# A change to a kernel

A Trainium2 kernel in raw Bass. Each change is traced through the code before it is run; then its result is given, and at the end why.

## The inputs

The reference program's inputs, by name, type and shape:

~~~text
x: float32 [4, 256, 256]
itok_BxS_13_99985: int32 [4, 256]
ctx_2048: float32 [4, 256, 256]
L0_attn_W_in: float32 [1344, 256]
L0_attn_conv_w: float32 [768, 4]
L0_attn_dt_bias: float32 [64]
L0_attn_A_log: float32 [64]
L0_attn_D: float32 [64]
L0_attn_norm_w: float32 [512]
L0_attn_W_out: float32 [256, 512]
L0_ffn_conv_w: float32 [256, 2]
L0_ffn_Wq: float32 [256, 128]
L0_ffn_Wk: float32 [256, 128]
L0_ffn_Wv: float32 [256, 256]
L0_ffn_Wg: float32 [256, 256]
L0_ffn_router_w: float32 [16, 16, 2]
L0_ffn_Wout: float32 [256, 256]
~~~

## The kernel

This version passes the check below. Parts that the changes do not touch are left out, as marked.

~~~python
from contextlib import ExitStack
import concourse.bass as bass
from concourse import mybir
ALU = mybir.AluOpType
ACT = mybir.ActivationFunctionType
F32 = mybir.dt.float32
I32 = mybir.dt.int32
BF16 = mybir.dt.bfloat16
AX_X = mybir.AxisListType.X
P = 128
B, L, D = 4, 256, 256
C = L // P
KD = D // P
HID, H, PH, N = 512, 64, 8, 128
MZ = HID // P
MX = (HID + 2 * N) // P
WIN = HID + MX * P + P
E = 4
VOCAB = 12500
EPS = 1e-5
QH, QK, QV = 16, 8, 16
DK, DV = 128, 256
PAIR_AT = [sum(B - d for d in range(lag)) for lag in range(B)]
NPAIR = sum(B - d for d in range(B))
LEVELS = [(128, 32), (32, 8), (8, 2), (2, 1)]
NL = len(LEVELS)
QUARTER = P // 4
SRC = [(lv, i) for lv in range(NL - 1) for i in range(1, 4)]
NS = len(SRC)
SEAM = NS + NL
NSLOT = SEAM + 1
EARLY = 8
BY_POOL = 4
USES = [NL, NL + 1]
NU = sum(USES)
SUMMED = [n - NL + 1 for n in USES]
NTERM = NU + C
# ... lines 38 to 64 left out
def decoder_layer(nc, t, out):
    ctx = ExitStack()
    with ctx:
        def sb(name, shape, dt=F32):
            return ctx.enter_context(nc.sbuf_tensor(name, shape, dt))
        def sem(name):
            return ctx.enter_context(nc.semaphore(name))
        PS = ctx.enter_context(nc.psum_tensor("PS", [P, 8, 512], F32))
# ... lines 73 to 84 left out
        w3 = sb("w3", [P, KD, 2 * DK + 2 * DV])
# ... lines 86 to 89 left out
        mask = sb("mask", [P, E, B * L], BF16)
        st = sb("st", [P, B * C, 6])
        mv = sb("mv", [P, B * C, 2])
        ve = sb("ve", [P, B * C])
        rs = sb("rs", [P, B * C])
        mhalf = sb("mhalf", [P, B * C])
        ones = sb("ones", [P, 1])
        avec = sb("avec", [P, 1])
        zT_all = sb("zT_all", [P, MZ, B * L])
        xs_all = sb("xs_all", [P, B * C, HID])
        cb_all = sb("cb_all", [P, B, C + 1, P])
        dtok_all = sb("dtok_all", [P, B * C, P])
        ARENA = 28100
        arena = sb("arena", [P, ARENA])
        def places(region, at, *shapes):
            views = []
            for shape in shapes:
                size = 1
                for n in shape:
                    size *= n
                assert at + size <= region.shape[1]
                v = region[:, at:at + size]
                names = "abcde"[:len(shape)]
                if len(shape) > 1:
                    v = v.rearrange(f"p ({' '.join(names)}) -> p {' '.join(names)}",
                                    **dict(zip(names[1:], shape[1:])))
                views.append(v)
                at += size
            return views
# ... lines 119 to 121 left out
        CHUNKS = B * NSLOT * C * H + C * NS * HID
        cbm, junk, xsd, srcx, coefd, yzT, sq, cbd, ms, rms, term = places(
            arena, CHUNKS, (C, NL + 1, P), (C, P), (C, HID), (HID,), (C, H), (C, MZ, P), (C, MZ, P),
            (C,), (C,), (C,), (NTERM, HID))
        h_sb, ids_f, ge_f, w_in = places(arena, CHUNKS, (2, C, D), (B * L,), (3, B * L // 2), (KD, WIN))
        ids = ids_f.bitcast(I32)
        ge = ge_f.bitcast(BF16)
        (h2, hm, st2, mv2, ve2, rs2, st3, mv3, ve3, rs3, q_all, k_all, v_all, g_all, delta, rwd, h3, sg, p,
         h3_prev, cacc, xc3, qk, ra, rb, vr, prod, pv, wl, eq, ind, th, cnt, sc, mu, var, rsh, nwt, osq) = places(
            arena, 0, (2, D), (E, KD, L), (2, 6), (2, 2), (2,), (2,), (2, 6), (2, 2), (2,), (2,),
            (C * B, DK), (C * B, DK), (C * B, DV), (C * B, DV), (C * B, QH), (DV,), (2, D), (KD, L), (KD, L),
            (C * 3, KD, P), (2, KD, P), (2, KD, P), (2, 2 * DK), (2, 2 * DK), (2, 2 * DK), (2, DV),
            (C, NPAIR * DK), (C, NPAIR * DV), (C, NPAIR * QH), (C, NPAIR * QH), (C, B * QH), (C, B * QH),
            (C, B * QH), (C, B * QH), (C, B * QH), (C, B * QH), (C, B * QH), (C, B * QH), (C, B * DV))
        assert 2 * D + E * KD * L + 64 <= 2 * NSLOT * C * H
        pm, ogT = places(zT_all.rearrange("p m t -> p (m t)"), 0, (E, KD, L), (C, B, KD, P))
        oc, og = places(xs_all.rearrange("p i n -> p (i n)"), 0, (C, B * DV), (C, B * DV))
        OUT_BANKS = ((2, 7), (3, 4))
        def after(b, per, k):
            return per * (b + 1) + k
        def before(b, per, k):
            return per * b + k
        sems = {}
        def counted(name, per):
            sems[name] = (sem(name), per)
            return sems[name][0]
        in_x = [sem(f"in_x{c}") for c in range(C)]
        in_ident, in_dt, in_w1, in_small, in_const, in_ids, in_late = (sem(n) for n in
            ("in_ident", "in_dt", "in_w1", "in_small", "in_const", "in_ids", "in_late"))
        v_setup = sem("v_setup")
        pool_setup = sem("pool_setup")
        w_out_ready = sem("w_out_ready")
        var_ready, rstd_ready = sem("var_ready"), sem("rstd_ready")
        h_ready = counted("h_ready", 2)
        hT_ps = counted("hT_ps", 2)
        hT_sb = counted("hT_sb", 2)
        xbc_ps = counted("xbc_ps", 3)
        z_ps = counted("z_ps", 1)
# ... lines 160 to 194 left out
        rs2_ready = counted("rs2_ready", 1)
        h2_ready = counted("h2_ready", 1)
# ... lines 197 to 203 left out
        x2_ready = counted("x2_ready", 1)
        set3 = sem("set3")
        ln3 = counted("ln3", 5)
# ... lines 207 to 212 left out
        xc3_ready = counted("xc3_ready", 1)
        pr_ps = counted("pr_ps", 2)
        pr_sb = counted("pr_sb", 3)
        rot_parts = counted("rot_parts", 3)
        rot_ready = counted("rot_ready", 2)
        dl_ready = counted("dl_ready", 2)
        th_ready, prod0_ready, wl_ready, pv_pool, pv_far = (sem(n) for n in
            ("th_ready", "prod0_ready", "wl_ready", "pv_pool", "pv_far"))
        chain3 = sem("chain3")
        oc_ready, osq_ready, ocg_ready, og_ready = (sem(n) for n in
            ("oc_ready", "osq_ready", "ocg_ready", "og_ready"))
        ogT_ps, ogT_sb, o3_ps, out_ready = (sem(n) for n in ("ogT_ps", "ogT_sb", "o3_ps", "out_ready"))
        stored = sem("stored")
        def prev_slot(j):
            return j + (j // 2 if isinstance(j, int) else 0)
        def two_positions(i):
            return slice(2 * i * DV, (2 * i + 2) * DV)
        def passes(eng, body):
            body(0, first=True, last=False)
            with eng.Fori(1, B - 1) as b:
                body(b, first=False, last=False)
            body(B - 1, first=False, last=True)
        def tok(ap, b):
            return ap[..., bass.ts(b, L)]
        def heads(ap):
            return ap.rearrange("p (h d) -> p h d", d=PH)
        def over_head(ap):
            return ap.unsqueeze(2).broadcast_to([P, H, PH])
        def levels_of(c):
            return [*range(NL)] if c == 0 else ["seam", *range(NL)]
        def by_block(ap, lv):
            par, blk = LEVELS[lv]
            return ap.rearrange("p (q i r) -> p i q r", i=4, r=blk)
        def product_bank(u):
            return 4 + (u % 2 if u > 1 else 1 - u)
        def terms(c):
            at = sum(USES[:c]) + c
            return [*range(at, at + USES[c] + 1)]
        block = ctx.enter_context(nc.Block())
        @block.sync
        def _(sp):
            for c in range(C):
                sp.dma_start(x_all[:, c * B:(c + 1) * B, :], t["x"][:, c * P:(c + 1) * P, :].rearrange("b p d -> p b d"))\
                    .then_inc(in_x[c], 16)
            sp.dma_start(ident[:, :], t["ident"]).then_inc(in_ident, 16)
            w_in_dram = t["w_in"].rearrange("(k p) n -> p k n", p=P)
            sp.dma_start(w_in[:, :, WIN - P:], w_in_dram[:, :, WIN - P:]).then_inc(in_dt, 16)
            sp.dma_start(dt_bias[:, :], t["dt_bias"]).then_inc(in_dt, 16)
            sp.dma_start(a_log[:, :], t["a_log"]).then_inc(in_dt, 16)
            sp.dma_start(sign[:, :], t["sign"]).then_inc(in_dt, 16)
            sp.dma_start(w_in[:, :, 0:WIN - P], w_in_dram[:, :, 0:WIN - P]).then_inc(in_w1, 16)
            sp.dma_start(conv_w[:, :, :], t["conv_w"].rearrange("(m p) k -> p m k", p=P)).then_inc(in_w1, 16)
            sp.dma_start(norm_w[:, :], t["norm_w"].rearrange("(m p) -> p m", p=P), allow_slow_non_contiguous=True).then_inc(in_small, 16)
            sp.dma_start(d_bc[:, :], t["d"].partition_broadcast(P)).then_inc(in_small, 16)
            sp.dma_start(w_out[:, :, :], t["w_out"].rearrange("(m p) n -> p m n", p=P)).then_inc(in_small, 16)
            sp.dma_start(decay_m[:, :, :], t["decay_masks"].rearrange("p (s j) -> p s j", j=P)).then_inc(in_const, 16)
            sp.dma_start(cb_m[:, :, :], t["cb_masks"].rearrange("p (s j) -> p s j", j=P)).then_inc(in_const, 16)
            for c in range(C):
                sp.dma_start(ids[:, c * B * P:(c + 1) * B * P].rearrange("p (b t) -> p b t", b=B),
                             t["ids"][:, c * P:(c + 1) * P].partition_broadcast(P)).then_inc(in_ids, 16)
            sp.dma_start(ctxw[:, :, :, :], t["ctxT"].rearrange("e (k p) n -> p e k n", p=P)).then_inc(in_late, 16)
            sp.dma_start(w3[:, :, :], t["w3"].rearrange("(k p) n -> p k n", p=P)).then_inc(in_late, 16)
            sp.dma_start(conv3_w[:, :, :], t["conv3_w"].rearrange("(k p) w -> p k w", p=P)).then_inc(in_late, 16)
            sp.dma_start(rw[:, :, :, :], t["router_w"].partition_broadcast(P)).then_inc(in_late, 16)
            sp.dma_start(w_out3[:, :, :], t["w_out3"].rearrange("(k p) n -> p k n", p=P)).then_inc(in_late, 16)
            sp.dma_start(rot[:, :, :, :], t["rot"].rearrange("p (i s d) -> p i s d", i=C * B, s=2)).then_inc(in_late, 16)
            for c in range(C):
                for i in range(2):
                    sp.wait_ge(out_ready, 2 * c + i + 1)
                    slots = slice(c * B + 2 * i, c * B + 2 * i + 2)
                    sp.dma_start(out[2 * i:2 * i + 2, c * P:(c + 1) * P, :].rearrange("b p d -> p b d"),
                                 x_all[:, slots, :]).then_inc(stored, 16)
            sp.wait_ge(stored, 16 * 2 * C)
        @block.tensor
        def _(pe):
# ... lines 288 to 308 left out
            def xbc_product(b):
                for q in range(MX // 2):
                    pe.wait_ge(taps, before(b, 18, 6 * q + 6))
                    for m in range(2):
                        for k in range(KD):
                            col = HID + (2 * q + m) * P
                            mm = pe.matmul(PS[:, 2 + q, m * L:(m + 1) * L], w_in[:, k, col:col + P],
                                           hT_all[:, k, bass.ts(b, L)], start=(k == 0), stop=(k == KD - 1))
                    mm.then_inc(xbc_ps, 1)
            def z_product(b):
                pe.wait_ge(z_sb, before(b, 1, 1))
                for m in range(MZ):
                    for k in range(KD):
                        mm = pe.matmul(PS[:, m // 2, (m % 2) * L:(m % 2 + 1) * L], w_in[:, k, m * P:(m + 1) * P],
                                       hT_all[:, k, bass.ts(b, L)], start=(k == 0), stop=(k == KD - 1))
                mm.then_inc(z_ps, 1)
            def by_token(b):
                pe.wait_ge(tok_sb, before(b, 3, 3))
                pe.wait_ge(dtok_sb, 1)
                for c in range(C):
                    pe.wait_ge(xc_ready, after(b, 3, 2 + c))
                    for m in range(MZ):
                        mm = pe.transpose(PS[:, 7 - c, m * P:(m + 1) * P], xc[:, m, c * P:(c + 1) * P], ident[:, :])
                    mm.then_inc(tok_ps, 1)
                for s, (cj, ci) in enumerate(((0, 0), (1, 1), (0, 1))):
                    mm = pe.matmul(PS[:, 5, s * P:(s + 1) * P], xc[:, MZ, cj * P:(cj + 1) * P],
                                   xc[:, MZ + 1, ci * P:(ci + 1) * P], start=True, stop=True)
                mm.then_inc(tok_ps, 1)
# ... lines 337 to 351 left out
            def exponents(b):
                pe.wait_ge(ex_sb, before(b, 2, 2))
                EX = PS[:, 0:4, :].rearrange("p a (s c h) -> p (a s) c h", c=C, h=H)
# ... lines 355 to 363 left out
            def product(b, c, u, lv):
# ... lines 365 to 375 left out
                else:
                    pe.wait_ge(src0_ready, after(b, 4, 2 * c + (2 if lv else 1)))
                    if lv:
                        pe.wait_ge(src1_ready, after(b, C, c + 1))
# ... lines 380 to 384 left out
            def sum_terms(b, c):
                pe.wait_ge(p_taken, after(b, NU, sum(USES[:c + 1])))
                pe.wait_ge(summed, after(b, sum(SUMMED), sum(SUMMED[:c + 1])))
                pe.wait_ge(yz_ready, after(b, C, c) if c else before(b, C, C))
                mine = [(terms(c)[0], "own")] + [(terms(c)[1 + j], levels_of(c)[j]) for j in range(SUMMED[c], USES[c])]
                for m in range(MZ):
# ... lines 391 to 397 left out
            def project(b, c):
                pe.wait_ge(yz_ready, after(b, C, c + 1))
                pe.wait_ge(x1_ready, after(b, C, c) if c else before(b, C, C))
                for m in range(MZ):
                    pe.matmul(PS[:, 7, 0:D], yzT[:, c, m, :], w_out[:, m, :], start=(m == 0), stop=(m == MZ - 1))
            def square_sum(b, c):
                pe.wait_ge(sq_ready, after(b, C, c + 1))
                for m in range(MZ):
                    mm = pe.matmul(PS[:, 7, D:D + 1], sq[:, c, m, :], ones[:, :], start=(m == 0), stop=(m == MZ - 1))
                mm.then_inc(o1_ps, 1)
            def expert_transpose(j):
                pe.wait_ge(hm_ready, before(j, 1, 1))
                pe.wait_ge(h2_ready, after(j, 1, 1))
                for c in range(C):
                    for k in range(KD):
                        mm = pe.transpose(PS[:, 0, k * L + c * P:k * L + (c + 1) * P],
                                          h2[:, c, k * P:(k + 1) * P], ident[:, :])
                mm.then_inc(h2T_ps, 1)
# ... lines 416 to 444 left out
            def up(b, m):
                pe.wait_ge(hm_ready, after(b, 1, 1))
                pe.wait_ge(p_ready, before(b, 1, 1))
                for e in range(E):
                    for k in range(KD):
                        mm = pe.matmul(PS[:, 1, m * L:(m + 1) * L], ctxw[:, e, k, m * P:(m + 1) * P],
                                       hm[:, e, k, :], start=(e == 0 and k == 0), stop=(e == E - 1 and k == KD - 1))
                if m == KD - 1:
                    mm.then_inc(s_ps, 1)
            def down(b):
                pe.wait_ge(pm_ready, after(b, 1, 1))
                pe.wait_ge(pm_far_ready, after(b, 1, 1))
                pe.wait_ge(x2_ready, before(b, 1, 1))
                for c in range(C):
                    for e in range(E):
                        for k in range(KD):
                            mm = pe.matmul(PS[:, 2, c * D:(c + 1) * D], pm[:, e, k, c * P:(c + 1) * P],
                                           ctxw[:, e, k, :], start=(e == 0 and k == 0), stop=(e == E - 1 and k == KD - 1))
                mm.then_inc(y2_ps, 1)
            def retention_transpose(b):
                pe.wait_ge(h3T_sb, before(b, 1, 1))
                pe.wait_ge(h3_ready, after(b, 1, 1))
                for c in range(2):
                    for k in range(KD):
                        mm = pe.transpose(PS[:, 3, (c * KD + k) * P:(c * KD + k + 1) * P],
                                          h3[:, c, k * P:(k + 1) * P], ident[:, :])
                mm.then_inc(h3T_ps, 1)
            def retention_project(b, slots=(0, 1)):
                pe.wait_ge(xc3_ready, after(b, 1, 1))
                pe.wait_ge(pr_sb, before(b, 3, 3))
                for c in slots:
                    for k in range(KD):
                        pe.matmul(PS[:, 4 + c, :], xc3[:, c, k, :], w3[:, k, 0:2 * DK + DV],
                                  start=(k == 0), stop=(k == KD - 1))
                    for k in range(KD):
                        mm = pe.matmul(PS[:, 6, c * DV:(c + 1) * DV], xc3[:, c, k, :],
                                       w3[:, k, 2 * DK + DV:], start=(k == 0), stop=(k == KD - 1))
                    mm.then_inc(pr_ps, 1)
            def experts(b, first, last):
                up(b, 0)
                if first:
                    sum_terms(B - 1, 1)
                else:
                    retention_transpose(b - 1)
                up(b, 1)
                if not first:
                    retention_project(b - 1, (0,) if last else (0, 1))
                if not last:
                    expert_transpose(b + 1)
                if first:
                    project(B - 1, 1)
                    square_sum(B - 1, 1)
                down(b)
                if last:
                    retention_project(b - 1, (1,))
            passes(pe, experts)
            retention_transpose(B - 1)
            retention_project(B - 1)
            pe.wait_ge(x2_ready, after(B - 1, 1, 1))
            for c in range(C):
                for i in range(2):
                    pe.wait_ge(og_ready, 2 * c + i + 1)
                    if c:
                        pe.wait_ge(ogT_sb, i + 1)
# ... lines 509 to 524 left out
        def _(act):
# ... lines 526 to 541 left out
            act.wait_ge(sp_act, 2)
            act.activation(sp2[:, :], sp1[:, :], ACT.Exp, scale=-1.0).then_inc(sp_act, 1)
            act.activation(avec[:, :], a_log[:, :], ACT.Exp).then_inc(sp_act, 1)
            act.wait_ge(sp_act, 3)
            act.activation(sp1[:, :], sp2[:, :], ACT.Ln, bias=1.0).then_inc(sp_act, 1)
            act.preload_act_table_set("silu_and_others")
            act.wait_ge(in_w1, 32)
            def copy_by_token(b):
                for c in range(C):
                    act.wait_ge(tok_ps, after(b, 3, c + 1))
                    act.wait_ge(in_w1, 32)
                    act.activation(xs_all[:, b * C + c, :], PS[:, 7 - c, :], ACT.Copy).then_inc(tok_sb, 1)
                act.wait_ge(tok_ps, after(b, 3, 3))
                act.wait_ge(in_w1, 32)
                act.activation(cb_all[:, b, :, :], PS[:, 5, 0:3 * P].rearrange("p (s i) -> p s i", i=P), ACT.Copy)\
                   .then_inc(tok_sb, 1)
# ... lines 558 to 582 left out
            EX = PS[:, 0:4, :].rearrange("p a (s c h) -> p (a s) (c h)", c=C, h=H)
            def decays(b):
                ex = ex_all[:, b, :, :, :].rearrange("p s c h -> p s (c h)")
                act.wait_ge(ex_ps, after(b, 2, 1))
                act.wait_ge(in_w1, 32)
                act.activation(ex[:, 0:EARLY], EX[:, 0:EARLY], ACT.Exp).then_inc(ex_sb, 1)
                act.wait_ge(ex_ps, after(b, 2, 2))
                act.wait_ge(in_w1, 32)
                act.activation(ex[:, EARLY:NSLOT], EX[:, EARLY:NSLOT], ACT.Exp).then_inc(ex_sb, 1)
            def squares(b, c):
                act.wait_ge(o1_ps, before(b, C, c + 1))
                act.wait_ge(yz_ready, after(b, C, c + 1))
                act.activation(sq[:, c, :, :], yzT[:, c, :, :], ACT.Square).then_inc(sq_ready, 1)
            def seam_copy(b):
                act.wait_ge(p_taken, before(b, NU, USES[0] + 1))
                act.wait_ge(in_w1, 32)
                act.activation(cbm[:, 1, NL, :], cb_all[:, b, C, :], ACT.Copy).then_inc(seam_ready, 1)
            def diagonal(b, c):
                act.wait_ge(coef_ready, before(b, C, c + 1))
                act.wait_ge(diag_ready, after(b, C, c + 1))
                act.activation(junk[:, c, :], junk[:, c, :], ACT.Copy, accum_out=cbd[:, c:c + 1]).then_inc(diag_sum, 1)
            def chunks(b, first, last):
                seam_copy(b)
                if not first:
                    squares(b - 1, 1)
                if not last:
                    decays(b + 1)
                diagonal(b, 1)
                squares(b, 0)
                if not last:
                    diagonal(b + 1, 0)
# ... lines 614 to 619 left out
            def expert_silu(b):
                act.wait_ge(p_ready, before(b, 1, 1))
                act.wait_ge(s_ps, after(b, 1, 1))
                act.activation(sg[:, :, :], PS[:, 1, :].rearrange("p (k t) -> p k t", k=KD), ACT.Silu)\
                   .then_inc(sg_ready, 1)
            def retention_silu(j):
                act.wait_ge(pr_ps, before(j, 2, 2))
                act.wait_ge(conv3, after(j, 2, 2))
                act.activation(xc3[:, :, :, :], cacc[:, :, :, :], ACT.Silu).then_inc(xc3_ready, 1)
                act.wait_ge(in_late, 96)
                act.activation(h3_prev[:, prev_slot(j) + 1, :, :],
                               PS[:, 3, KD * P:].rearrange("p (k t) -> p k t", k=KD), ACT.Copy).then_inc(h3T_sb, 1)
            def retention_parts(j):
                act.wait_ge(rot_ready, before(j, 2, 2))
                act.wait_ge(pr_ps, after(j, 2, 2))
                act.activation(qk[:, :, 0:DK], PS[:, 4:6, 0:DK], ACT.Silu)
                act.activation(qk[:, :, DK:2 * DK], PS[:, 4:6, DK:2 * DK], ACT.Copy).then_inc(pr_sb, 1)
                act.activation(v_all[:, bass.ds(2 * j, 2), :], PS[:, 4:6, 2 * DK:2 * DK + DV], ACT.Copy)\
                   .then_inc(pr_sb, 1)
                act.activation(g_all[:, bass.ds(2 * j, 2), :], PS[:, 6, :].rearrange("p (i n) -> p i n", i=2), ACT.Silu)\
                   .then_inc(pr_sb, 1)
            def scores(c):
                act.wait_ge(dl_ready, after(2 * c + 1, 2, 2))
                act.activation(th[:, c, :], delta[:, c * B:(c + 1) * B, :].rearrange("p b h -> p (b h)"), ACT.Tanh,
                               scale=0.5).then_inc(th_ready, 1)
            def head_squares(c):
                for i in range(2):
                    act.wait_ge(oc_ready, 2 * c + i + 1)
                    act.activation(osq[:, c, two_positions(i)], oc[:, c, two_positions(i)], ACT.Square).then_inc(osq_ready, 1)
            def copy_ogT(c):
                for i in range(2):
                    act.wait_ge(ogT_ps, 2 * c + i + 1)
                    act.activation(ogT[:, c, 2 * i:2 * i + 2, :, :].rearrange("p b k t -> p (b k t)"), PS[:, i, :],
                                   ACT.Copy).then_inc(ogT_sb, 1)
            def experts(b, first, last):
                if not first:
                    retention_silu(b - 1)
                expert_silu(b)
                if last:
                    scores(0)
                if not first:
                    retention_parts(b - 1)
            passes(act, experts)
            retention_silu(B - 1)
            head_squares(0)
            retention_parts(B - 1)
            scores(1)
            copy_ogT(0)
            head_squares(1)
            copy_ogT(1)
        @block.gpsimd
        def _(pool):
            for name in ("cbm_ready", "src0_ready", "summed", "diag_ready", "rms_ready", "rs2_ready", "rs3_ready", "pm_far_ready",
                         "rot_parts", "rot_ready"):
                pool.sem_inc(*sems[name])
            pool.memset(mhalf[:, :], -0.5).then_inc(pool_setup, 1)
            pool.wait_ge(var_ready, 1)
            pool.wait_ge(pool_setup, 1)
            pool.tensor_tensor(rs[:, :], ve[:, :], mhalf[:, :], ALU.pow).then_inc(rstd_ready, 1)
            pool.wait_ge(in_ids, 32)
            per = VOCAB // E
            for i in range(E - 1):
                pool.tensor_scalar(ge[:, i, :], ids, float(per * (i + 1)), None, ALU.is_ge).then_inc(pool_setup, 1)
            pool.wait_ge(pool_setup, E)
            pool.tensor_scalar(mask[:, 0, :], ge[:, 0, :], -1.0, 1.0, ALU.mult, ALU.add)
            for i in range(1, E - 1):
                pool.tensor_tensor(mask[:, i, :], ge[:, i - 1, :], ge[:, i, :], ALU.subtract)
# ... lines 687 to 703 left out
            def first_sources(b, c):
                pool.wait_ge(ex_sb, after(b, 2, 1))
                pool.wait_ge(xsd_ready, after(b, C, c + 1))
                pool.wait_ge(in_const, 32)
                for s in range(BY_POOL):
                    ins = pool.tensor_tensor(heads(src[:, c, s, :]), heads(xsd[:, c, :]),
                                             over_head(ex_all[:, b, s, c, :]), ALU.mult)
                    if s in (2, BY_POOL - 1):
                        ins.then_inc(src0_ready, 1)
            def add_term(b, c, j):
                own, n = terms(c)[0], sum(SUMMED[:c]) + j
                if j:
                    pool.wait_ge(summed, after(b, sum(SUMMED), n))
                else:
                    pool.wait_ge(own_ready, after(b, C, c + 1))
                pool.wait_ge(p_taken, after(b, NU, sum(USES[:c]) + j + 1))
                pool.tensor_tensor(term[:, own, :], term[:, own, :], term[:, terms(c)[1 + j], :], ALU.add)\
                    .then_inc(summed, 1)
            def inverse_rms(b, c):
                pool.wait_ge(ms_ready, after(b, C, c + 1))
                pool.tensor_tensor(rms[:, c:c + 1], ms[:, c:c + 1], mhalf[:, 0:1], ALU.pow).then_inc(rms_ready, 1)
            def expert_rstd(b):
                pool.wait_ge(ln2, after(b, 5, 5))
                pool.tensor_tensor(rs2[:, :], ve2[:, :], mhalf[:, 0:2], ALU.pow).then_inc(rs2_ready, 1)
            def chunks(b, first, last):
                for c in range(C):
# ... lines 730 to 748 left out
            def retention_rstd(j):
                pool.wait_ge(ln3, after(j, 5, 5))
                pool.tensor_tensor(rs3[:, :], ve3[:, :], mhalf[:, 0:2], ALU.pow).then_inc(rs3_ready, 1)
            def mask_products(j):
                pool.wait_ge(y2_ps, before(j, 1, 1))
                pool.wait_ge(p_ready, after(j, 1, 1))
                pool.wait_ge(in_const, 32)
                for e in range(E // 2, E):
                    ins = pool.tensor_tensor(pm[:, e, :, :], p[:, :, :],
                                             mask[:, e, bass.ts(j, L)].unsqueeze(1).broadcast_to([P, KD, L]), ALU.mult)
                ins.then_inc(pm_far_ready, 1)
# ... lines 760 to 762 left out
                def table(part, a, z):
                    return rot[:, bass.ds(2 * j, 2), part, a:z].unsqueeze(2).broadcast_to([P, 2, 2 * QH, z - a])
# ... lines 765 to 777 left out
            def own_position(c):
                pool.wait_ge(rot_ready, after(2 * c + 1, 2, 2))
                pool.tensor_tensor(prod[:, c, 0:B * DK].rearrange("p (b n) -> p b n", b=B),
                                   q_all[:, c * B:(c + 1) * B, :], k_all[:, c * B:(c + 1) * B, :], ALU.mult)\
                    .then_inc(prod0_ready, 1)
# ... lines 783 to 794 left out
            def gated(c):
                pool.wait_ge(pr_sb, after(2 * c + 1, 3, 3))
                pool.wait_ge(oc_ready, 2 * c + 2)
                pool.tensor_tensor(og[:, c, :], oc[:, c, :],
                                   g_all[:, c * B:(c + 1) * B, :].rearrange("p b n -> p (b n)"), ALU.mult)\
                    .then_inc(ocg_ready, 1)
            def experts(b, first, last):
                if not first:
                    retention_rstd(b - 1)
                if not last:
                    expert_rstd(b + 1)
                if last:
                    own_position(0)
                mask_products(b)
                if first:
                    inverse_rms(B - 1, 1)
                if last:
                    far_values(0)
                if last:
                    retention_rstd(B - 1)
                if not first:
                    rotate(b - 1)
# ... lines 817 to 823 left out
        def _(dve):
# ... lines 825 to 836 left out
            dve.wait_ge(v_setup, B * C + 1)
            dve.tensor_scalar(ve[:, :], mv[:, :, 1], EPS, None, ALU.add).then_inc(var_ready, 1)
            dve.wait_ge(rstd_ready, 1)
            with dve.Fori(0, B // 2) as pair:
# ... lines 841 to 848 left out
            for i in range(2):
                dve.wait_ge(dt_ps, i + 1)
                dve.wait_ge(sp_act, i + 1)
                dve.tensor_scalar(dt_raw[:, i * 2 * L:(i + 1) * 2 * L], PS[:, i, :], dt_bias[:, :], 0.0,
                                  ALU.add, ALU.max).then_inc(sp_dve, 1)
            dve.wait_ge(sp_act, 5)
            dve.tensor_tensor(avec[:, :], avec[:, :], sign[:, :], ALU.mult).then_inc(sp_dve, 1)
            dve.wait_ge(sp_dve, 3)
            dve.tensor_tensor(dt_raw[:, :], dt_raw[:, :], sp1[:, :], ALU.add).then_inc(sp_dve, 1)
            dve.wait_ge(sp_dve, 4)
            dve.tensor_scalar(dt_raw[:, :], dt_raw[:, :], avec[:, :], None, ALU.mult).then_inc(dtT_ready, 1)
            dve.wait_ge(in_w1, 32)
            with dve.Fori(0, B) as b:
                for q in range(MX // 2):
                    dve.wait_ge(tap3, after(b, 3, q + 1))
                    for tap in range(1, 4):
                        for m in range(2):
# ... lines 866 to 868 left out
                            dve.scalar_tensor_tensor(acc[:, 2 * q + m, tap:], PS[:, 2 + q, m * L:(m + 1) * L - tap],
                                                     conv_w[:, 2 * q + m, 3 - tap:4 - tap], acc[:, 2 * q + m, tap:],
                                                     ALU.mult, ALU.add).then_inc(taps, 1)
            dve.wait_ge(in_small, 48)
            for m in range(MZ):
# ... lines 874 to 877 left out
            def dt_xs(b, c):
                i = b * C + c
                dve.wait_ge(src0_ready, before(b, 4, 2 * c + 2))
                dve.tensor_tensor(heads(xsd[:, c, :]), heads(xs_all[:, i, :]), over_head(dtok_all[:, i, 0:H]),
                                  ALU.mult).then_inc(xsd_ready, 1)
            def decayed(b, c, slots):
                dve.wait_ge(xsd_ready, after(b, C, c + 1))
                dve.wait_ge(ex_sb, after(b, 2, 2 if slots[-1] >= EARLY else 1))
                for s in slots:
                    ins = dve.tensor_tensor(heads(src[:, c, s, :]), heads(xsd[:, c, :]),
                                            over_head(ex_all[:, b, s, c, :]), ALU.mult)
                    if s == NS - 1:
                        ins.then_inc(src1_ready, 1)
            def decayed_to_end(b):
                dve.wait_ge(xsd_ready, after(b, C, 1))
                dve.wait_ge(ex_sb, after(b, 2, 2))
                dve.tensor_tensor(heads(srcx), heads(xsd[:, 0, :]), over_head(ex_all[:, b, SEAM, 0, :]),
                                  ALU.mult).then_inc(srcx_ready, 1)
            def own_factor(b, c):
                dve.wait_ge(diag_sum, after(b, C, c + 1))
                dve.scalar_tensor_tensor(coefd[:, c, :], dtok_all[:, b * C + c, 0:H], cbd[:, c:c + 1], d_bc[:, :],
                                         ALU.mult, ALU.add).then_inc(coef_ready, 1)
            def own_term(b, c):
                dve.wait_ge(yT_ps, before(b, C, c + 1))
                dve.wait_ge(coef_ready, after(b, C, c + 1))
                dve.tensor_tensor(heads(term[:, terms(c)[0], :]), heads(xs_all[:, b * C + c, :]),
                                  over_head(coefd[:, c, :]), ALU.mult).then_inc(own_ready, 1)
            def take(b, c, j, lv):
                u = sum(USES[:c]) + j
                slot = SEAM if lv == "seam" else NS + lv
                dve.wait_ge(ex_sb, after(b, 2, 2))
                dve.wait_ge(p_ps, after(b, NU, u + 1))
                dve.tensor_tensor(heads(term[:, terms(c)[1 + j], :]), heads(PS[:, product_bank(u), :]),
                                  over_head(ex_all[:, b, slot, c, :]), ALU.mult).then_inc(p_taken, 1)
            def gate(b, c):
                dve.wait_ge(o1_ps, before(b, C, c + 1))
                dve.wait_ge(yT_ps, after(b, C, c + 1))
                dve.tensor_tensor(yzT[:, c, :, :], PS[:, 6, :].rearrange("p (m t) -> p m t", m=MZ),
                                  zT_all[:, :, bass.ds((b * C + c) * P, P)], ALU.mult).then_inc(yz_ready, 1)
            def mean_square(b, c):
                dve.wait_ge(o1_ps, after(b, C, c + 1))
                dve.tensor_scalar(ms[:, c:c + 1], PS[:, 7, D:D + 1], 1.0 / HID, EPS, ALU.mult, ALU.add)\
                    .then_inc(ms_ready, 1)
            def residual(b, c):
                i = b + c * B
                dve.wait_ge(rms_ready, after(b, C, c + 1))
                dve.scalar_tensor_tensor(x_all[:, i, :], PS[:, 7, 0:D], rms[:, c:c + 1], x_all[:, i, :],
                                         ALU.mult, ALU.add).then_inc(x1_ready, 1)
            def statistics(b, chain, stats, moments, v_eps):
                for c in range(C):
                    dve.bn_stats(stats[:, c, :], x_all[:, b * C + c, :]).then_inc(chain, 1)
                dve.wait_ge(chain, after(b, 5, 2))
                dve.memset(v_eps[:, :], EPS)
                for c in range(C):
                    dve.bn_aggr(moments[:, c, :], stats[:, c, :]).then_inc(chain, 1)
                dve.wait_ge(chain, after(b, 5, 4))
                dve.tensor_tensor(v_eps[:, :], moments[:, :, 1], v_eps[:, :], ALU.add).then_inc(chain, 1)
            def normalise(b, rstd_done, moments, rstd, done, dst):
                dve.wait_ge(rstd_done, after(b, 1, 1))
                for c in range(C):
                    ins = dve.tensor_scalar(dst[:, c, :], x_all[:, b * C + c, :], moments[:, c, 0:1], rstd[:, c:c + 1],
                                            ALU.subtract, ALU.mult)
                ins.then_inc(done, 1)
            def mask_tokens(b):
                dve.wait_ge(h2T_ps, after(b, 1, 1))
                for e in range(E):
                    ins = dve.tensor_tensor(hm[:, e, :, :], PS[:, 0, :].rearrange("p (k t) -> p k t", k=KD),
                                            mask[:, e, bass.ts(b, L)].unsqueeze(1).broadcast_to([P, KD, L]), ALU.mult)
                ins.then_inc(hm_ready, 1)
# ... lines 947 to 985 left out
            def gate_up(b):
                dve.wait_ge(pm_far_ready, before(b, 1, 1))
                dve.wait_ge(sg_ready, after(b, 1, 1))
                dve.tensor_tensor(p[:, :, :], PS[:, 1, :].rearrange("p (k t) -> p k t", k=KD), sg[:, :, :],
                                  ALU.mult).then_inc(p_ready, 1)
                dve.wait_ge(y2_ps, before(b, 1, 1))
                dve.wait_ge(p_ready, after(b, 1, 1))
                for e in range(E // 2):
                    ins = dve.tensor_tensor(pm[:, e, :, :], p[:, :, :],
                                            mask[:, e, bass.ts(b, L)].unsqueeze(1).broadcast_to([P, KD, L]), ALU.mult)
                ins.then_inc(pm_ready, 1)
            def expert_residual(b):
                dve.wait_ge(y2_ps, after(b, 1, 1))
                dve.tensor_tensor(x_all[:, bass.ts(b, C), :], PS[:, 2, :].rearrange("p (c n) -> p c n", c=C),
                                  x_all[:, bass.ts(b, C), :], ALU.add).then_inc(x2_ready, 1)
            def convolve(j):
                now = PS[:, 3, :].rearrange("p (i k t) -> p i k t", i=2, k=KD)
                dve.wait_ge(h3T_sb, before(j, 1, 1))
                dve.wait_ge(h3T_ps, after(j, 1, 1))
                for k in range(KD):
                    ins = dve.tensor_scalar(cacc[:, :, k, :], now[:, :, k, :], conv3_w[:, k, 1:2], None, ALU.mult)
                ins.then_inc(conv3, 1)
                dve.wait_ge(conv3, after(j, 2, 1))
                for i in range(2):
                    for k in range(KD):
                        prev = now[:, 0, k, :] if i else h3_prev[:, prev_slot(j), k, :]
                        ins = dve.scalar_tensor_tensor(cacc[:, i, k, :], prev, conv3_w[:, k, 0:1], cacc[:, i, k, :],
                                                       ALU.mult, ALU.add)
                ins.then_inc(conv3, 1)
            def route(j):
                dve.wait_ge(pr_sb, after(j, 3, 2))
                dve.tensor_tensor(vr[:, :, :], v_all[:, bass.ds(2 * j, 2), :], rwd.unsqueeze(1).broadcast_to([P, 2, DV]),
                                  ALU.mult).then_inc(dl_ready, 1)
                dve.wait_ge(dl_ready, after(j, 2, 1))
                dve.tensor_reduce(delta[:, bass.ds(2 * j, 2), :], vr.rearrange("p i (h d) -> p i h d", d=QV), AX_X,
                                  ALU.add).then_inc(dl_ready, 1)
            n_links = [0]
            def link(ins):
                n_links[0] += 1
                ins.then_inc(chain3, 1)
                dve.wait_ge(chain3, n_links[0])
            def by_head(ap, width):
                return ap.rearrange("p (h d) -> p h d", d=width)
            def by_slot(ap, width):
                return ap.rearrange("p b (h d) -> p (b h) d", d=width)
            def over(ap, n, width):
                return ap.unsqueeze(2).broadcast_to([P, n, width])
# ... lines 1033 to 1069 left out
            def weigh(c, lag):
                s0, at, n = c * B, PAIR_AT[lag], B - lag
                link(dve.tensor_tensor(by_head(pv[:, c, at * DV:(at + n) * DV], QV),
                                       by_slot(v_all[:, s0:s0 + n, :], QV),
                                       over(wl[:, c, at * QH:(at + n) * QH], n * QH, QV), ALU.mult))
            def sum_values(c, lag):
                at, n = PAIR_AT[lag], B - lag
                if lag == B - 2:
                    dve.wait_ge(pv_far, c + 1)
                link(dve.tensor_tensor(pv[:, c, lag * DV:B * DV], pv[:, c, lag * DV:B * DV],
                                       pv[:, c, at * DV:(at + n) * DV], ALU.add))
            def centre(c):
                o = by_head(pv[:, c, 0:B * DV], QV)
                link(dve.tensor_reduce(mu[:, c, :], o, AX_X, ALU.add))
                for i in range(2):
                    hs = slice(2 * i * QH, (2 * i + 2) * QH)
                    dve.scalar_tensor_tensor(by_head(oc[:, c, two_positions(i)], QV), over(mu[:, c, hs], 2 * QH, QV), -1.0 / QV,
                                             o[:, hs, :], ALU.mult, ALU.add).then_inc(oc_ready, 1)
            def scale_heads(c):
                v, r, w = var[:, c, :], rsh[:, c, :], nwt[:, c, :]
                for i in range(2):
                    dve.wait_ge(osq_ready, 2 * c + i + 1)
                    ins = dve.tensor_reduce(v[:, 2 * i * QH:(2 * i + 2) * QH], by_head(osq[:, c, two_positions(i)], QV), AX_X,
                                            ALU.add)
                link(ins)
                link(dve.tensor_scalar(v, v, 1.0 / QV, EPS, ALU.mult, ALU.add))
                link(dve.tensor_scalar(r.bitcast(I32), v.bitcast(I32), -0.5, float(0x5F3759DF), ALU.mult, ALU.add))
                for _ in range(3):
                    link(dve.scalar_tensor_tensor(w, r, -0.5, r, ALU.mult, ALU.mult))
                    link(dve.tensor_tensor(w, w, v, ALU.mult))
                    link(dve.scalar_tensor_tensor(r, w, 1.5, r, ALU.add, ALU.mult))
                dve.wait_ge(ocg_ready, c + 1)
                for i in range(2):
                    part = by_head(og[:, c, two_positions(i)], QV)
                    dve.tensor_tensor(part, part, over(r[:, 2 * i * QH:(2 * i + 2) * QH], 2 * QH, QV), ALU.mult)\
                        .then_inc(og_ready, 1)
            def retention_residual(c):
                for i in range(2):
                    dve.wait_ge(o3_ps, 2 * c + i + 1)
                    rows = x_all[:, c * B + 2 * i:c * B + 2 * i + 2, :]
                    dve.tensor_tensor(rows, PS[:, OUT_BANKS[c][i], :].rearrange("p (b n) -> p b n", n=D), rows,
                                      ALU.add).then_inc(out_ready, 1)
            def experts(b, first, last):
                if first:
                    dve.wait_ge(x1_ready, after(B - 1, C, 1))
                else:
                    dve.wait_ge(x2_ready, after(b - 1, 1, 1))
                    statistics(b - 1, ln3, st3, mv3, ve3)
                if not last:
                    statistics(b + 1, ln2, st2, mv2, ve2)
                if not first:
                    normalise(b - 1, rs3_ready, mv3, rs3, h3_ready, h3)
                if not last:
                    normalise(b + 1, rs2_ready, mv2, rs2, h2_ready, h2)
                if not first:
                    convolve(b - 1)
                gate_up(b)
                if first:
                    mean_square(B - 1, 1)
                if last:
                    pair_weights(0)
                if not last:
                    mask_tokens(b + 1)
                if first:
                    residual(B - 1, 1)
                    for c in range(C):
                        dve.memset(h3_prev[:, 3 * c, :, :], 0.0)
                    dve.tensor_tensor(rwd.rearrange("p (h d) -> p h d", h=QH), rw[:, :, :, 1], rw[:, :, :, 0],
                                      ALU.subtract).then_inc(set3, 1)
                    dve.wait_ge(set3, 1)
                    dve.wait_ge(x1_ready, after(B - 1, C, C))
                elif last:
                    weigh(0, 0)
                else:
                    route(b - 1)
                expert_residual(b)
            gate(B - 1, 1)
            dve.wait_ge(in_late, 96)
            passes(dve, experts)
            dve.wait_ge(x2_ready, after(B - 1, 1, 1))
            statistics(B - 1, ln3, st3, mv3, ve3)
            normalise(B - 1, rs3_ready, mv3, rs3, h3_ready, h3)
            weigh(0, 1)
            sum_values(0, 1)
            convolve(B - 1)
            route(B - 2)
            sum_values(0, 2)
            centre(0)
            scale_heads(0)
            route(B - 1)
            pair_weights(1)
            weigh(1, 0)
            weigh(1, 1)
            sum_values(1, 1)
            sum_values(1, 2)
            centre(1)
# ... lines 1166 to 1168 left out
_INS = {
# ... lines 1170 to 1173 left out
def kernel(x, itok_BxS_13_99985, ctx_2048, L0_attn_W_in, L0_attn_conv_w, L0_attn_dt_bias, L0_attn_A_log, L0_attn_D,
# ... lines 1175 to 1195 left out
    t = {k: nc.dram_tensor(f"in_{k}", a.shape, mybir.dt.from_np(a.dtype), kind="ExternalInput").ap()
         for k, a in arrays.items()}
    out = nc.dram_tensor("out", (B, L, D), F32, kind="ExternalOutput").ap()
# ... lines 1199 to 1202 left out
~~~

## The check

Each version is built for the chip and then run in the instruction-level simulator with its race detector on. The run must end, and the outputs must be finite and agree with the reference within bounds. A version can fail by a data race, a semaphore race, a deadlock, NaN or inf, wrong values, a read of memory that it has not written, or a refusal by the build. The simulator fills memory that was never written with NaN and refuses most reads of bytes that still belong to an earlier tile.

## Change 1, to the kernel above

~~~diff
--- before.py
+++ after.py
@@ -93,6 +93,7 @@
         ve = sb("ve", [P, B * C])
         rs = sb("rs", [P, B * C])
         mhalf = sb("mhalf", [P, B * C])
+        eps_col = sb("eps_col", [P, 1])
         ones = sb("ones", [P, 1])
         avec = sb("avec", [P, 1])
         zT_all = sb("zT_all", [P, MZ, B * L])
@@ -127,7 +128,7 @@
         ids = ids_f.bitcast(I32)
         ge = ge_f.bitcast(BF16)
         (h2, hm, st2, mv2, ve2, rs2, st3, mv3, ve3, rs3, q_all, k_all, v_all, g_all, delta, rwd, h3, sg, p,
-         h3_prev, cacc, xc3, qk, ra, rb, vr, prod, pv, wl, eq, ind, th, cnt, sc, mu, var, rsh, nwt, osq) = places(
+         h3_prev, cacc, xc3, qk, ra, rb, vr, prod, pv, wl, eq, ind, th, cnt, sc, mu, var, rsh, dev, osq) = places(
             arena, 0, (2, D), (E, KD, L), (2, 6), (2, 2), (2,), (2,), (2, 6), (2, 2), (2,), (2,),
             (C * B, DK), (C * B, DK), (C * B, DV), (C * B, DV), (C * B, QH), (DV,), (2, D), (KD, L), (KD, L),
             (C * 3, KD, P), (2, KD, P), (2, KD, P), (2, 2 * DK), (2, 2 * DK), (2, 2 * DK), (2, DV),
@@ -150,6 +151,7 @@
             ("in_ident", "in_dt", "in_w1", "in_small", "in_const", "in_ids", "in_late"))
         v_setup = sem("v_setup")
         pool_setup = sem("pool_setup")
+        eps_set = sem("eps_set")
         w_out_ready = sem("w_out_ready")
         var_ready, rstd_ready = sem("var_ready"), sem("rstd_ready")
         h_ready = counted("h_ready", 2)
@@ -219,8 +221,8 @@
         th_ready, prod0_ready, wl_ready, pv_pool, pv_far = (sem(n) for n in
             ("th_ready", "prod0_ready", "wl_ready", "pv_pool", "pv_far"))
         chain3 = sem("chain3")
-        oc_ready, osq_ready, ocg_ready, og_ready = (sem(n) for n in
-            ("oc_ready", "osq_ready", "ocg_ready", "og_ready"))
+        oc_ready, osq_ready, ocg_ready, hvar_ready, dev_ready, og_ready = (sem(n) for n in
+            ("oc_ready", "osq_ready", "ocg_ready", "hvar_ready", "dev_ready", "og_ready"))
         ogT_ps, ogT_sb, o3_ps, out_ready = (sem(n) for n in ("ogT_ps", "ogT_sb", "o3_ps", "out_ready"))
         stored = sem("stored")
         def prev_slot(j):
@@ -469,17 +471,20 @@
                         mm = pe.transpose(PS[:, 3, (c * KD + k) * P:(c * KD + k + 1) * P],
                                           h3[:, c, k * P:(k + 1) * P], ident[:, :])
                 mm.then_inc(h3T_ps, 1)
-            def retention_project(b, slots=(0, 1)):
+            def queries_values(b):
                 pe.wait_ge(xc3_ready, after(b, 1, 1))
                 pe.wait_ge(pr_sb, before(b, 3, 3))
-                for c in slots:
+                for c in range(2):
                     for k in range(KD):
-                        pe.matmul(PS[:, 4 + c, :], xc3[:, c, k, :], w3[:, k, 0:2 * DK + DV],
-                                  start=(k == 0), stop=(k == KD - 1))
+                        mm = pe.matmul(PS[:, 4 + c, :], xc3[:, c, k, :], w3[:, k, 0:2 * DK + DV],
+                                       start=(k == 0), stop=(k == KD - 1))
+                mm.then_inc(pr_ps, 1)
+            def output_gates(b):
+                for c in range(2):
                     for k in range(KD):
                         mm = pe.matmul(PS[:, 6, c * DV:(c + 1) * DV], xc3[:, c, k, :],
                                        w3[:, k, 2 * DK + DV:], start=(k == 0), stop=(k == KD - 1))
-                    mm.then_inc(pr_ps, 1)
+                mm.then_inc(pr_ps, 1)
             def experts(b, first, last):
                 up(b, 0)
                 if first:
@@ -488,7 +493,9 @@
                     retention_transpose(b - 1)
                 up(b, 1)
                 if not first:
-                    retention_project(b - 1, (0,) if last else (0, 1))
+                    queries_values(b - 1)
+                    if not last:
+                        output_gates(b - 1)
                 if not last:
                     expert_transpose(b + 1)
                 if first:
@@ -496,10 +503,11 @@
                     square_sum(B - 1, 1)
                 down(b)
                 if last:
-                    retention_project(b - 1, (1,))
+                    output_gates(b - 1)
             passes(pe, experts)
             retention_transpose(B - 1)
-            retention_project(B - 1)
+            queries_values(B - 1)
+            output_gates(B - 1)
             pe.wait_ge(x2_ready, after(B - 1, 1, 1))
             for c in range(C):
                 for i in range(2):
@@ -631,11 +639,12 @@
                                PS[:, 3, KD * P:].rearrange("p (k t) -> p k t", k=KD), ACT.Copy).then_inc(h3T_sb, 1)
             def retention_parts(j):
                 act.wait_ge(rot_ready, before(j, 2, 2))
-                act.wait_ge(pr_ps, after(j, 2, 2))
+                act.wait_ge(pr_ps, after(j, 2, 1))
                 act.activation(qk[:, :, 0:DK], PS[:, 4:6, 0:DK], ACT.Silu)
                 act.activation(qk[:, :, DK:2 * DK], PS[:, 4:6, DK:2 * DK], ACT.Copy).then_inc(pr_sb, 1)
                 act.activation(v_all[:, bass.ds(2 * j, 2), :], PS[:, 4:6, 2 * DK:2 * DK + DV], ACT.Copy)\
                    .then_inc(pr_sb, 1)
+                act.wait_ge(pr_ps, after(j, 2, 2))
                 act.activation(g_all[:, bass.ds(2 * j, 2), :], PS[:, 6, :].rearrange("p (i n) -> p i n", i=2), ACT.Silu)\
                    .then_inc(pr_sb, 1)
             def scores(c):
@@ -651,6 +660,10 @@
                     act.wait_ge(ogT_ps, 2 * c + i + 1)
                     act.activation(ogT[:, c, 2 * i:2 * i + 2, :, :].rearrange("p b k t -> p (b k t)"), PS[:, i, :],
                                    ACT.Copy).then_inc(ogT_sb, 1)
+            def head_deviations(c):
+                act.wait_ge(hvar_ready, c + 1)
+                act.activation(dev[:, c, :], var[:, c, :], ACT.Sqrt, scale=1.0 / QV, bias=eps_col[:, :])\
+                   .then_inc(dev_ready, 1)
             def experts(b, first, last):
                 if not first:
                     retention_silu(b - 1)
@@ -661,11 +674,14 @@
                     retention_parts(b - 1)
             passes(act, experts)
             retention_silu(B - 1)
+            act.wait_ge(eps_set, 1)
             head_squares(0)
+            head_deviations(0)
             retention_parts(B - 1)
             scores(1)
             copy_ogT(0)
             head_squares(1)
+            head_deviations(1)
             copy_ogT(1)
         @block.gpsimd
         def _(pool):
@@ -673,6 +689,7 @@
                          "rot_parts", "rot_ready"):
                 pool.sem_inc(*sems[name])
             pool.memset(mhalf[:, :], -0.5).then_inc(pool_setup, 1)
+            pool.memset(eps_col[:, :], EPS).then_inc(eps_set, 1)
             pool.wait_ge(var_ready, 1)
             pool.wait_ge(pool_setup, 1)
             pool.tensor_tensor(rs[:, :], ve[:, :], mhalf[:, :], ALU.pow).then_inc(rstd_ready, 1)
@@ -799,10 +816,10 @@
                                    g_all[:, c * B:(c + 1) * B, :].rearrange("p b n -> p (b n)"), ALU.mult)\
                     .then_inc(ocg_ready, 1)
             def experts(b, first, last):
+                if not last:
+                    expert_rstd(b + 1)
                 if not first:
                     retention_rstd(b - 1)
-                if not last:
-                    expert_rstd(b + 1)
                 if last:
                     own_position(0)
                 mask_products(b)
@@ -1086,18 +1103,14 @@
                     dve.scalar_tensor_tensor(by_head(oc[:, c, two_positions(i)], QV), over(mu[:, c, hs], 2 * QH, QV), -1.0 / QV,
                                              o[:, hs, :], ALU.mult, ALU.add).then_inc(oc_ready, 1)
             def scale_heads(c):
-                v, r, w = var[:, c, :], rsh[:, c, :], nwt[:, c, :]
+                v, r = var[:, c, :], rsh[:, c, :]
                 for i in range(2):
                     dve.wait_ge(osq_ready, 2 * c + i + 1)
                     ins = dve.tensor_reduce(v[:, 2 * i * QH:(2 * i + 2) * QH], by_head(osq[:, c, two_positions(i)], QV), AX_X,
                                             ALU.add)
-                link(ins)
-                link(dve.tensor_scalar(v, v, 1.0 / QV, EPS, ALU.mult, ALU.add))
-                link(dve.tensor_scalar(r.bitcast(I32), v.bitcast(I32), -0.5, float(0x5F3759DF), ALU.mult, ALU.add))
-                for _ in range(3):
-                    link(dve.scalar_tensor_tensor(w, r, -0.5, r, ALU.mult, ALU.mult))
-                    link(dve.tensor_tensor(w, w, v, ALU.mult))
-                    link(dve.scalar_tensor_tensor(r, w, 1.5, r, ALU.add, ALU.mult))
+                ins.then_inc(hvar_ready, 1)
+                dve.wait_ge(dev_ready, c + 1)
+                link(dve.reciprocal(r, dev[:, c, :]))
                 dve.wait_ge(ocg_ready, c + 1)
                 for i in range(2):
                     part = by_head(og[:, c, two_positions(i)], QV)
@@ -1112,15 +1125,15 @@
             def experts(b, first, last):
                 if first:
                     dve.wait_ge(x1_ready, after(B - 1, C, 1))
-                else:
-                    dve.wait_ge(x2_ready, after(b - 1, 1, 1))
-                    statistics(b - 1, ln3, st3, mv3, ve3)
                 if not last:
                     statistics(b + 1, ln2, st2, mv2, ve2)
+                    normalise(b + 1, rs2_ready, mv2, rs2, h2_ready, h2)
                 if not first:
+                    expert_residual(b - 1)
+                    dve.wait_ge(x2_ready, after(b - 1, 1, 1))
+                    dve.memset(ve3[:, :], 0.0)
+                    statistics(b - 1, ln3, st3, mv3, ve3)
                     normalise(b - 1, rs3_ready, mv3, rs3, h3_ready, h3)
-                if not last:
-                    normalise(b + 1, rs2_ready, mv2, rs2, h2_ready, h2)
                 if not first:
                     convolve(b - 1)
                 gate_up(b)
@@ -1142,17 +1155,17 @@
                     weigh(0, 0)
                 else:
                     route(b - 1)
-                expert_residual(b)
             gate(B - 1, 1)
             dve.wait_ge(in_late, 96)
             passes(dve, experts)
+            expert_residual(B - 1)
             dve.wait_ge(x2_ready, after(B - 1, 1, 1))
             statistics(B - 1, ln3, st3, mv3, ve3)
             normalise(B - 1, rs3_ready, mv3, rs3, h3_ready, h3)
             weigh(0, 1)
-            sum_values(0, 1)
             convolve(B - 1)
             route(B - 2)
+            sum_values(0, 1)
             sum_values(0, 2)
             centre(0)
             scale_heads(0)
~~~

### Trace

1. The hunks, in order.
 - `eps_col = sb("eps_col", [P, 1])`: new SBUF column, 4 bytes per partition before padding.
 - `nwt` becomes `dev` in the arena list, same place and shape (C, B*QH).
 - New plain semaphores `eps_set`, `hvar_ready`, `dev_ready`.
 - PE: `retention_project` splits into `queries_values` (banks 4, 5) and `output_gates` (bank 6), each adding one to `pr_ps`. In the last pass the gates run after `down`.
 - ACT: `retention_parts` waits for `pr_ps` twice. `head_deviations` is added, with a wait on `eps_set`.
 - Pool: memset of `eps_col`; `expert_rstd` moves ahead of `retention_rstd`.
 - DVE: the Newton chain becomes `reciprocal` of `dev`. `expert_residual(b)` moves into the next pass. There is an added memset of `ve3`, and `sum_values(0, 1)` moves after `route(B - 2)`.

2. `eps_col`. Writer: `pool.memset(eps_col[:, :], EPS).then_inc(eps_set, 1)`. Reader: ACT Sqrt with `bias=eps_col[:, :]`, behind `act.wait_ge(eps_set, 1)`. The producing instruction carries the increment. The bias is an fp32 [P, 1] column over 128 partitions, a form ScalarE takes. This semaphore has one increment and one wait of 1.

3. `pr_ps` counts. `counted("pr_ps", 2)` and `after(j, 2, k) = 2(j+1)+k`. For j=0 the waits are 3 and 4, above the initial 2. `queries_values(0)` brings it to 3 and `output_gates(0)` to 4. For j=2 the values are 7 and 8, for j=3 they are 9 and 10. ACT reads `PS[:, 4:6, ...]` after 3, when both slots' QKV groups are finished, since MATMULs complete in program order. It reads `PS[:, 6, :]` only after 4. While ACT reads banks 4 and 5, PE may write bank 6, a different bank, so there is no collision.

4. Does `output_gates` overwrite bank 6 before its old values are read? It has no wait of its own, but `queries_values(b)` earlier on the PE queue holds `pe.wait_ge(pr_sb, before(b, 3, 3))`, and the third `pr_sb` increment of b-1 belongs to the `g_all` read of bank 6. Each two-matmul group in bank 6 finishes before the next starts. The operand `xc3` is next written by `retention_silu(j+1)`, behind `act.wait_ge(pr_ps, before(j+1, 2, 2))`, which needs both increments of j. The delayed gates of j=2 are therefore covered too.

5. DVE by passes.
 - b=0: wait for x1, `statistics(1)`, `normalise(1)`, `gate_up(0)`, `mask_tokens(1)`, `residual(3, 1)`, wait for all of x1. No expert residual.
 - b=1: `statistics(2)`, `normalise(2)`, `expert_residual(0)`, wait, `statistics(0)` on `ln3`, `normalise(0)`, `convolve(0)`, `gate_up(1)`, `mask_tokens(2)`, `route(0)`.
 - b=2: the same with 3 and 1.
 - b=3: `expert_residual(2)`, `statistics(2)`, `normalise(2)`, `convolve(2)`, `gate_up(3)`, `pair_weights(0)`, `weigh(0, 0)`.
 - After: `expert_residual(3)`, wait, `statistics(3)`.
 Every residual runs once. The slots read early by `statistics(b + 1)` are 2b+2 and 2b+3. In pass 0 these are 2 and 3, which belong to token chunk 0, covered by `x1_ready, after(B - 1, C, 1)`. In passes 1 and 2 they are 4 to 7, covered by `after(B - 1, C, C)` at the end of pass 0. No expert residual has touched those slots.

6. Does the moved residual close a wait cycle? `expert_residual(b-1)` waits for `y2_ps` of `down(b-1)`, in PE's previous pass. That needs `pm_ready` from `gate_up(b-1)`, `pm_far_ready` from Pool's `mask_products(b-1)`, and x2 of b-2, all previous-pass work. Before that `down`, PE needs xc3 of b-2 and `h2_ready` of b, both from DVE's or ACT's previous pass. PE `down(b)` needs x2 of b-1, which DVE supplies early in pass b. Bank 2 is rewritten only past that wait. For `down(0)`, `before(0, 1, 1)` is 1, the counted start value. After the loop, DVE's `expert_residual(3)` depends on `down(3)`, which now comes before `output_gates(2)`. No cycle.

7. Pool against DVE. DVE finishes `ln2` of b+1 and then stops for `rs2_ready`, before it starts `ln3` of b-1. Pool now serves `expert_rstd(b + 1)` first, so the order agrees. With the old Pool order this would have been a cycle; the same hunk removes it. In the last pass only `retention_rstd(2)` is due first. `retention_rstd(3)` needs `ln3` of 3, which needs `down(3)`. Pool's `mask_products(3)` precedes it. `far_values` is left out in part and its position is unchanged.

8. The added `dve.memset(ve3[:, :], 0.0)`. Can it overtake Pool's read of `ve3`, or land over EPS? Pool read it in `retention_rstd(b-2)`, and DVE waited for `rs3_ready` in `normalise(b-2)`. Ahead of the EPS memset stand two `bn_stats` with increments and `dve.wait_ge(chain, after(b, 5, 2))`. ScalarE/VectorE/GpSimdE queues are strict FIFO by the Trainium skill's PSUM page, which does not by itself make data visible; here a real wait on later instructions of the queue stands between the two writes. The final add reads EPS after chain count 4. The zero is dead.

9. Reused buffers. `h3` is rewritten by `normalise(b-1)` after `convolve(b-2)` waited for `h3T_ps`. `h2` is rewritten by `normalise(b+1)` after `mask_tokens(b)` waited for `h2T_ps`. `retention_transpose(b)` overwrites bank 3 only past `h3_ready` of b, which DVE issues after `convolve(b-1)`; ACT's read is covered by `h3T_sb`. `cacc` is guarded by `dve.wait_ge(h3T_sb, before(j, 1, 1))`, whose increment follows ACT's Silu read. Each keeps its order.

10. `head_deviations`. The DVE reductions write `var`, and the second increments `hvar_ready` to c+1. ACT reads `var`, writes `dev`, and increments `dev_ready`. DVE waits for c+1 and runs `link(dve.reciprocal(r, dev[:, c, :]))`, whose link wait precedes the reads of `r`. The first reduction has no increment, but the second reduction's completion follows it on the same queue, as `link(ins)` used it before. Values: sqrt(sum/16 + EPS), then its reciprocal, equals the inverse root the Newton steps approximated. The 58 ULP measured for sqrt is harmless. Every read of `nwt` in the printed lines is gone.

11. Sqrt is outside the Silu set. The Trainium skill's ScalarE page warns that a missing function gives wrong values silently, and says a compiler pass normally puts a load before each activation that needs one. ACT already mixes Exp and Ln with Silu after an explicit preload, so a function change is not new to this queue.

12. The tail for deadlock. ACT: `retention_silu(3)`, squares(0), deviations(0), parts(3), `scores(1)`. DVE: `weigh(0, 1)`, `convolve(3)`, `route(2)`, sums, `centre(0)`, `scale_heads(0)`, `route(3)`. `route(2)` needs `pr_sb` of parts(2), done by ACT in its last pass once PE issues the two projections of 2. `scale_heads(0)` needs ACT only through deviations(0), before parts(3), while `route(3)` needs parts(3) later. For c=1, deviations(1) directly follows squares(1), and `copy_ogT(0)` before them needs only og of c=0. `sum_values(0, 1)` still follows `weigh(0, 1)` and precedes lag 2, and the link counts stay sequential.

13. Weighing. No ordering fault was found. The riskiest new access is the delayed bank 6 group of j=2, closed by `pr_sb, before(b, 3, 3)` ahead of it and by the second `pr_ps` wait before the `g_all` read. Remaining doubt lies in the omitted tail lines and the table switch. The forecast is a pass.

Verdict before the run: it passes the check (chance of passing: 86 in 100).

### Result

The version passed the check.

## Why change 1 passed

A near version failed with a data race:

~~~text
RaceCondition: Single-core race (core 0)
READ(arena) without proper synchronization with prior op WRITE(arena) which is Pool instruction #11, but this READ is only synchronized with Pool instructions through #10.
Prior Instruction I-1508 :  PL TensorScalarPtr out=[dt.bfloat16@arena_set+38912:[[56200, 128], [1, 1024]]] in=[dt.int32@arena_set+17408:[[28100, 128], [1, 1024]], 9375] op0=AluOpType.is_ge reverse0=False op1=AluOpType.bypass reverse1=False apply_transpose=False is_tensor_scalar_addr=False is_scalar_tensor_tensor=False is_tensor_tensor_scan=False negate_second_output=False  update:S[pool_setup]++1
[cut]
~~~

From that version to this one:

~~~diff
--- before.py
+++ after.py
@@ -152,4 +152,5 @@
         v_setup = sem("v_setup")
         pool_setup = sem("pool_setup")
+        eps_set = sem("eps_set")
         w_out_ready = sem("w_out_ready")
         var_ready, rstd_ready = sem("var_ready"), sem("rstd_ready")
@@ -674,4 +675,5 @@
             passes(act, experts)
             retention_silu(B - 1)
+            act.wait_ge(eps_set, 1)
             head_squares(0)
             head_deviations(0)
@@ -688,5 +690,5 @@
                 pool.sem_inc(*sems[name])
             pool.memset(mhalf[:, :], -0.5).then_inc(pool_setup, 1)
-            pool.memset(eps_col[:, :], EPS).then_inc(pool_setup, 1)
+            pool.memset(eps_col[:, :], EPS).then_inc(eps_set, 1)
             pool.wait_ge(var_ready, 1)
             pool.wait_ge(pool_setup, 1)
~~~

The easiest place to break was the count of `pool_setup`. In this version its increments are the `mhalf` memset (1) and three `ALU.is_ge` instructions (i = 0, 1, 2), 4 in all. So `pool.wait_ge(pool_setup, E)` with E = 4 needs every one of them. The new memset of `eps_col` counts on `eps_set`.

The near version incremented `pool_setup` there. The total became 5, and the wait for 4 could be met before the last comparison finished. The message fits: the unsynchronised WRITE is the Pool `is_ge` with 9375, and 9375 = 3125 × 3 is i = 2, with a bfloat16 output in `arena`. The message does not name the reader. It is likely the mask step `ge[:, i - 1, :], ge[:, i, :]` at i = 2.

The rule comes from the code's count and the message: a wait for a fixed total covers the last producer only while no other increment that can land before that producer's joins that semaphore.

The near version also lacked `act.wait_ge(eps_set, 1)`, and the printed lines added for ACT show no wait of its own for `eps_col` before Sqrt. No run shows a failure there (not run). The pass does not settle the chip.

The trace in hindsight. The forecast was right. Step 2 decided the new column: `eps_set` has one increment and one wait of 1, ahead of Sqrt. It never recounted `pool_setup` (1 + 3 = 4 = E), the count that the near version broke, so that risk was closed only in effect.

One step is false. Step 12 says "`scale_heads(0)` needs ACT only through deviations(0)"; it also waits `osq_ready` from `head_squares(0)`, which stands ahead of deviations on ACT, so no cycle follows.

Step 7's order holds by the printed lines. Step 12 rests partly on left-out tail lines, and step 7 on a partly left-out `far_values`. The result settles both doubts for the simulator only.

To carry over. When an instruction with an increment is added beside others that share a semaphore, recount that semaphore's total against every fixed wait on it, since one extra increment that can land before the last producer's lets the wait pass before that producer has finished.
